# A change to a kernel

A Trainium2 kernel in raw Bass. Each change is traced through the code before it is run; then its result is given, and at the end why.

## The inputs

From the reference program:

~~~python
kernel_name = 'mk_gnn_ffn_d2_gnn_r32_44c3b0'
~~~

The reference program's inputs, by name, type and shape:

~~~text
x: float32 [3125, 256]
src: int32 [53125]
dst: int32 [53125]
edge_attr_64: float32 [53125, 64]
L0_gnn_Wq: float32 [256, 256]
L0_gnn_Wk: float32 [256, 256]
L0_gnn_Wv: float32 [256, 256]
L0_gnn_We: float32 [64, 8]
L0_gnn_Wo: float32 [256, 256]
L0_gnn_bo: float32 [256]
L0_ffn_W1: float32 [256, 1024]
L0_ffn_b1: float32 [1024]
L0_ffn_Wg: float32 [1024, 8]
L0_ffn_bg: float32 [8]
L0_ffn_Wd: float32 [8, 1024, 256]
L0_ffn_bd: float32 [8, 256]
L1_gnn_W1: float32 [256, 256]
L1_gnn_W2: float32 [256, 256]
L1_gnn_b: float32 [256]
L1_ffn_Wr: float32 [256, 8]
L1_ffn_br: float32 [8]
L1_ffn_ln_g: float32 [8, 256]
L1_ffn_ln_b: float32 [8, 256]
L1_ffn_W1: float32 [8, 256, 1024]
L1_ffn_b1: float32 [8, 1024]
L1_ffn_W2: float32 [8, 1024, 256]
L1_ffn_b2: float32 [8, 256]
~~~

## The kernel

This version passes the check below. Parts that the changes do not touch are left out, as marked.

~~~python
from contextlib import ExitStack
import concourse.bass as bass
from concourse import mybir
F32 = mybir.dt.float32
BF16 = mybir.dt.bfloat16
I32 = mybir.dt.int32
ALU = mybir.AluOpType
ACT = mybir.ActivationFunctionType
AX = mybir.AxisListType
N_NODES, D = 3125, 256
N_EDGES, ED = 53125, 64
H, DH = 8, 32
# ... lines 13 to 15 left out
G = 5
NG = T // G
E = 128
# ... lines 19 to 23 left out
GI = 4
NK = J // G
EITER = NK // GI
AHEAD = 2
R = 42
# ... lines 29 to 32 left out
S = 128
# ... lines 34 to 41 left out
class Order:
    def __init__(self, sem):
        self.sem, self.n, self.base = sem, 0, 0
    def link(self, eng, ins):
        ins.then_inc(self.sem, 1)
        self.n += 1
        eng.wait_ge(self.sem, self.base + self.n)
    def turn(self, i, per):
        self.base, self.start, self.per = i * per, self.n, per
    def leave(self, turns):
        assert self.n - self.start == self.per, (self.n - self.start, self.per)
        self.base, self.n = 0, self.start + turns * self.per
def build(nc, x, src, dst, edge_attr_64, L0_gnn_Wq, L0_gnn_Wk, L0_gnn_Wv, L0_gnn_We, L0_gnn_Wo, L0_gnn_bo,
# ... lines 55 to 57 left out
    def sb(ctx, name, shape, dt=F32):
        return ctx.enter_context(nc.sbuf_tensor(name, shape, dt))
    def sb_high(ctx, name, shape, dt=F32):
        return ctx.enter_context(nc.sbuf_tensor(name, shape, dt, side="right"))
    def ps(ctx, name, shape, dt=F32):
        return ctx.enter_context(nc.psum_tensor(name, shape, dt))
    def sem(name):
        return top.enter_context(nc.semaphore(name))
# ... lines 66 to 69 left out
    with top:
# ... lines 71 to 77 left out
        f_rows = dram("f_rows", [N_NODES, D])
# ... lines 79 to 88 left out
        before = sb(top, "before", [E, E])
        ones = sb(top, "ones", [128, 128])
        rank8 = sb(top, "rank8", [P, T, X])
        src_i = sb(top, "src_i", [E, J], I32)
        dst_i = sb(top, "dst_i", [E, J], I32)
        dst_f = sb(top, "dst_f", [E, J])
        same = sb(top, "same", [E, J])
# ... lines 96 to 117 left out
        dve_order = Order(sem("dve_order"))
        act_order = Order(sem("act_order"))
        pool_order = Order(sem("pool_order"))
        s_group = [sem(f"group{n}_gathered") for n in range(NG)]
        GATHER = 16 * G
        carrier = sem("carrier")
# ... lines 124 to 131 left out
        def normalise(v, src_tile, dst_tile):
            v.sem_inc(carrier, 1)
# ... lines 134 to 136 left out
            v.sem_inc(carrier, 1)
# ... lines 138 to 140 left out
            dve_order.link(v, nc.vector.tensor_scalar(variance[:], mean_var[:, :, 1], LN_EPS, None, ALU.add))
# ... lines 142 to 152 left out
        def fetch_turned(tT, psum):
            for b in range(3):
                n = min(4, G * KD - 4 * b)
                last = nc.scalar.activation(tT[:, 4 * b:4 * b + n, :].rearrange("p n c -> p (n c)"),
                                            psum[:, b, 0:n * P], ACT.Copy)
# ... lines 158 to 176 left out
        s_kst = sem("k_stored")
# ... lines 178 to 181 left out
        s_got = [sem(f"rows{g}_gathered") for g in range(GI)]
        qr_ctx = ExitStack()
        qr = sb_high(qr_ctx, "qr", [E, GI, G, D])
        with ExitStack() as st:
# ... lines 186 to 193 left out
            prev_i = sb(st, "prev_i", [E, 1], I32)
# ... lines 195 to 198 left out
            rank_g = sb(st, "rank_g", [NK, G * ET])
            base_f = sb(st, "base_f", [NK, G])
            base_g = sb(st, "base_g", [NK, G], I32)
            base_p = sb(st, "base_p", [NK, G])
            local_g = sb(st, "local_g", [NK, G * E], BF16)
            src_g = sb(st, "src_g", [NK, G * ET], I32)
            src_gf = sb(st, "src_gf", [NK, G * ET])
# ... lines 206 to 213 left out
            dst_hi = sb(st, "dst_hi", [E, J], I32)
# ... lines 215 to 227 left out
            pos_i = sb(st, "pos_i", [P, T], I32)
            psT = ps(st, "psT0", [128, 3, 512])
            psQ = ps(st, "psQ0", [128, 2, 512])
            psR = ps(st, "psR0", [128, 2, 512])
            psP = ps(st, "psP0", [128, 512])
# ... lines 233 to 237 left out
            def _(sp):
# ... lines 239 to 254 left out
                sp.dma_start(src_g[0:NK - 1, :], src[0:(NK - 1) * G * ET].rearrange("(k e) -> k e", k=NK - 1)).then_inc(s_src, 16)
                sp.dma_start(src_g[NK - 1:NK, 0:N_EDGES - (NK - 1) * G * ET],
                             src[(NK - 1) * G * ET:N_EDGES].rearrange("(k e) -> k e", k=1)).then_inc(s_src, 16)
                sp.dma_start(src_i[0:FULL, :], src[0:FULL * J].rearrange("(p j) -> p j", p=FULL)).then_inc(s_srcp, 16)
                sp.dma_start(src_i[FULL:FULL + 1, 0:REST], rest(src)).then_inc(s_srcp, 16)
# ... lines 260 to 262 left out
                sp.dma_start(rank_g[:], ranks[0:ET * J].rearrange("(k e) -> k e", k=NK)).then_inc(s_rankd, 16)
# ... lines 264 to 270 left out
                sp.dma_start(locals_[0:NK * G * E].rearrange("(k e) -> k e", k=NK), local_g[:]).then_inc(s_localst, 16)
                sp.dma_start(locals_[NK * G * E:(NK + 1) * G * E].rearrange("(k e) -> k e", k=1), local_g[NK - 1:NK, :])\
# ... lines 273 to 282 left out
            def _(pool):
# ... lines 284 to 311 left out
                for g in range(AHEAD):
                    for u in range(G):
                        nc.gpsimd.indirect_dma_start(out=qr[:, g, u, :], out_offset=None, in_=q_rows,
                                                     in_offset=bass.IndirectOffsetOnAxis(ap=src_t[:, g, u:u + 1], axis=0))\
                          .then_inc(s_got[g], 16)
                pool.wait_ge(s_pos, 1)
                for t in range(T):
                    if t % G == 0:
                        pool.wait_ge(s_klo, t // G + 1)
                    nc.gpsimd.indirect_dma_start(out=k_rows, out_offset=bass.IndirectOffsetOnAxis(ap=pos_i[:, t:t + 1], axis=0),
                                                 in_=k3[:, t].rearrange("p c d -> p (c d)"), in_offset=None).then_inc(s_kst, 16)
                pool.wait_ge(s_kst, 16 * T)
            @block.scalar
            def _(act):
# ... lines 326 to 340 left out
                def fetch_normed(i):
                    act.wait_ge(s_tr0, i + 1)
                    for b in range(3):
                        n = min(4, G * KD - 4 * b)
                        at = i * G * KD + 4 * b
                        last = nc.scalar.activation(nT[:, at:at + n, :].rearrange("p n c -> p (n c)"), psT[:, b, 0:n * P], ACT.Copy)
                    last.then_inc(s_t0, 1)
                def fetch_queries(i):
                    for t in range(i * G, (i + 1) * G):
                        act.wait_ge(s_q0, t + 1)
                        nc.scalar.activation(x0[:, t, :], psQ[0:P, t % 2, 0:D], ACT.Copy, scale=DH ** -0.5).then_inc(s_q0e, 1)
                def first_part(i):
                    if i >= 2:
                        act.wait_ge(s_krem, i - 1)
                    for u in range(G):
                        act.wait_ge(s_k0, i * G + u + 1)
                        nc.scalar.activation(k_f[:, i % 2, u, :], psQ[0:P, (i * G + u) % 2, 0:D], ACT.Copy)\
                          .then_inc(s_k0e, 1)
                    act.wait_ge(s_k0e, i * G + G + 2)
                    nc.scalar.activation(k3[:, i * G:(i + 1) * G, 0, :], k_f[:, i % 2], ACT.Copy).then_inc(s_khi, 1)
                def middle_part(i):
                    act.wait_ge(s_krem, i + 1)
                    nc.scalar.activation(k3[:, i * G:(i + 1) * G, 1, :], k_r[:, i % 2], ACT.Copy).then_inc(s_kmid, 1)
# ... lines 364 to 379 left out
            def _(pe):
# ... lines 381 to 426 left out
                for u in range(G):
                    last = nc.tensor.transpose(psP[0:ET, u * NK:(u + 1) * NK], src_gf[:, u * ET:(u + 1) * ET], ident[0:NK, 0:NK])
# ... lines 429 to 446 left out
            def _(v):
                link = lambda ins: dve_order.link(v, ins)
# ... lines 449 to 501 left out
                nc.vector.memset(src_g[64:NK, :], 0).then_inc(s_pad, 1)
                nc.vector.memset(src_i[96:E, :], 0).then_inc(s_pad, 1)
                nc.vector.memset(same[:, 0:1], 0.0)
# ... lines 505 to 511 left out
                link(nc.vector.tensor_tensor(same[:, 1:J], dst_f[:, 1:J], dst_f[:, 0:J - 1], ALU.is_equal))
                nc.vector.tensor_tensor(begins[:, 0:1], dst_f[:, 0:1], prev_f[:], ALU.not_equal)
                link(nc.vector.tensor_scalar(begins[:, 1:J], same[:, 1:J], -1.0, 1.0, ALU.mult, ALU.add))
# ... lines 515 to 541 left out
                nc.vector.tensor_tensor(by_tile(local_g)[:, :, 0:ET], by_tile(rank_g), base_p[:].unsqueeze(2).to_broadcast([NK, G, ET]),
# ... lines 543 to 546 left out
                nc.vector.tensor_copy(src_t[0:ET, 0:NK], psP[0:ET, 0:J].rearrange("p (u k) -> p k u", u=G)).then_inc(s_srck, 1)
# ... lines 548 to 570 left out
        with ExitStack() as st:
            we2 = sb(st, "we2", [2 * ED, 2 * H])
            src_s = sb(st, "src_s", [E, GI, G], I32)
# ... lines 574 to 589 left out
            psE = ps(st, "psE1", [128, 2, 512])
            psS = ps(st, "psS1", [128, 2, 512])
            psC = ps(st, "psC1", [128, 512])
            psK = ps(st, "psK1", [128, 3, 512])
# ... lines 594 to 610 left out
            def _(sp):
# ... lines 612 to 614 left out
                def load_ea(i, g, tail):
                    at = bass.ds((i * GI * G + g * G) * ED, G * ED)
# ... lines 617 to 623 left out
                def load_locals(i, g):
                    sp.wait_ge(s_kt, i * GI + g + 2)
                    sp.wait_ge(s_kta, i * GI + g + 2)
                    sp.dma_start(loc[:, (g + 1) % GI, :], locals_[bass.ds((i * GI + g + 1) * G * E, G * E)]
                                 .partition_broadcast(3 * R)).then_inc(s_loc[(g + 1) % GI], 16)
                last_i, last_g = REST // G // GI, REST // G % GI
                with sp.Fori(0, last_i) as i:
# ... lines 631 to 636 left out
                with sp.Fori(last_i + 1, EITER) as i:
# ... lines 638 to 648 left out
            def _(pool):
                def gather(n, g):
                    pool.wait_ge(s_staged, n + g - AHEAD + 1)
                    pool.sem_inc(s_open, 1)
                    for u in range(G):
                        nc.gpsimd.indirect_dma_start(
                            out=qr[:, g, u, :], out_offset=None, in_=q_rows,
                            in_offset=bass.IndirectOffsetOnAxis(ap=src_s[:, g, u:u + 1], axis=0)).then_inc(s_got[g], 16)
                for g in range(AHEAD, GI):
                    gather(0, g)
                with pool.Fori(1, EITER) as i:
                    for g in range(GI):
                        gather(i * GI, g)
                for s in sems0:
                    pool.sem_clear(s)
            @block.scalar
            def _(act):
# ... lines 666 to 670 left out
                def stage(at, g):
                    nc.scalar.activation(src_s[:, g, :], src_t[:, at, :].rearrange("p a u -> p (a u)"), ACT.Copy)\
                      .then_inc(s_staged, 1)
                def k_onehots(slot, k_slot, turn):
                    act.wait_ge(s_loc[slot], 16 * (turn + 1))
                    act.wait_ge(s_kta, turn * GI + slot + GI)
                    act.sem_inc(carrier, 1)
# ... lines 678 to 680 left out
                    act.wait_ge(s_kabs, turn * GI + slot + 1)
                    act.sem_inc(carrier, 1)
# ... lines 683 to 689 left out
                with act.Fori(0, EITER) as i:
                    for g in range(GI):
                        act.wait_ge(s_free, i * GI + g + AHEAD + 1)
                        act.sem_inc(carrier, 1)
                        stage(bass.ds(i * GI + g + AHEAD, 1), (g + AHEAD) % GI)
                        act.wait_ge(s_ead, i * GI + g + 1 + GI)
                        nc.scalar.activation(eaT[:, g, 0:2 * E], psE[:, g % 2, 0:2 * E], ACT.Copy)
                        nc.scalar.activation(eaT[0:ED, g, 2 * E:3 * E], psE[0:ED, g % 2, 2 * E:3 * E], ACT.Copy)\
# ... lines 698 to 700 left out
                        act.sem_inc(carrier, 1)
                        nc.scalar.activation(score[:, :, bass.ds(i * GI * G + g * G, G)].rearrange("p h u -> p u h"),
                                             psS[:, g % 2, 0:G * H].rearrange("p (u h) -> p u h", h=H), ACT.Copy)\
                          .then_inc(s_esk, 1)
                for h in range(H):
                    act.wait_ge(s_dT, h + 1)
                    for c, (a, b) in enumerate(CHUNKS):
                        if b - a < CH:
                            nc.scalar.activation(turned[0:CH, h, 0:c, :].rearrange("t c q -> t (c q)"),
                                                 psK[0:CH, h % 3, 0:c * ET], ACT.Copy)
                            last = nc.scalar.activation(turned[0:b - a, h, c, :], psK[0:b - a, h % 3, c * ET:(c + 1) * ET], ACT.Copy)
                    last.then_inc(s_dk, 1)
            @block.tensor
            def _(pe):
# ... lines 715 to 719 left out
                with pe.Fori(0, EITER) as i:
                    for g in range(GI):
                        _, first = nc.values_load_multi_w_load_instructions(
                            base_i[0:1, bass.ds(i * GI * G + g * G, G)], engines=[mybir.EngineType.PE], min_val=0, max_val=KB - CB)
# ... lines 724 to 734 left out
                        for m, (a, b) in enumerate(BANKS):
                            pe.wait_ge(s_kfree, (i * GI + g) * 3 + m + 1)
                            for u in range(a, b):
                                for c in range(CB):
                                    last = nc.tensor.matmul(psK[:, m, (u - a) * D:(u - a + 1) * D],
                                                            oh_k[:, K_SLOT[g], c, u * E:(u + 1) * E],
                                                            kp[:, bass.ds(first[u] + c, 1), :].rearrange("p a d -> p (a d)"),
# ... lines 742 to 758 left out
                pe.wait_ge(s_free, GI + NK)
# ... lines 760 to 766 left out
            def _(v):
                def k_onehots(slot, k_slot, turn):
                    v.wait_ge(s_loc[slot], 16 * (turn + 1))
# ... lines 770 to 778 left out
                dve_order.link(v, last)
                for n in range(2):
                    dve_order.link(v, nc.vector.tensor_scalar(k_at[:], rank_p[:] if n == 0 else k_at[:], part_of[:, n:n + 1], None, ALU.add))
                dve_order.link(v, nc.vector.tensor_copy(src_f[:], src_i[:]))
                dve_order.link(v, nc.vector.tensor_scalar(lo[:], src_f[:], -float(P // 2), 1.0 / P, ALU.add, ALU.mult))
                dve_order.link(v, nc.vector.tensor_scalar(hi[:], lo[:], MAGIC, None, ALU.add))
                dve_order.link(v, nc.vector.tensor_scalar(hi[:], hi[:], MAGIC, None, ALU.subtract))
                dve_order.link(v, nc.vector.scalar_tensor_tensor(lo[:], hi[:], -float(P), src_f[:], ALU.mult, ALU.add))
                dve_order.link(v, nc.vector.tensor_scalar(k_neg[:], k_at[:], -1.0, None, ALU.mult))
# ... lines 788 to 790 left out
                with v.Fori(0, EITER) as i:
                    for g in range(GI):
                        at = bass.ds(i * GI * G + g * G, G)
# ... lines 794 to 806 left out
                        v.sem_inc(carrier, 1)
# ... lines 808 to 810 left out
                dve_order.link(v, nc.vector.tensor_copy(counts[:, 0, :], psC[0:P, 0:T]))
                dve_order.link(v, nc.vector.tensor_scalar(counts[0:1, 0, 0:1], counts[0:1, 0, 0:1], -float(PADS), None, ALU.add))
# ... lines 813 to 819 left out
        s_next, s_rows, s_cont = sem("next_loaded"), sem("heads_tails"), sem("carry_on_made")
        s_rowsT, s_lr, s_lrT = (sem(n) for n in ("rows_turned", "reach_made", "reach_turned"))
        s_dotz = sem("dots_zeroed")
# ... lines 823 to 825 left out
        s_wv, s_v0, s_v0e = sem("v_w_loaded"), sem("v0_done"), sem("v0_fetched")
        s_dot, s_xback, s_targets, s_m, s_ex, s_sums, s_sumst, s_over = (sem(n) for n in (
            "dots_loaded", "x_back", "targets_ready", "shifted", "exp_done", "sums_ready", "sums_stored", "over_done"))
        with ExitStack() as st:
            fmax = sb(st, "fmax", [E, H, J])
            rmax = sb(st, "rmax", [E, H, J])
            sums = sb(st, "sums", [E, J, H])
            next_i = sb(st, "next_i", [E, 1], I32)
# ... lines 834 to 846 left out
            psV = ps(st, "psV2", [128, 2, 512])
            psR = ps(st, "psR2", [128, 512])
            psL = ps(st, "psL2", [128, 512])
            psO = ps(st, "psO2", [128, 512])
# ... lines 851 to 853 left out
            def _(sp):
                sp.wait_ge(s_dotz, 1)
                for a, b in ((0, 112), (112, ET)):
                    sp.dma_start(dot[a:b], dot_rows.rearrange("h (p j) -> p h j", p=ET)[a:b]).then_inc(s_dot, 16)
                sp.wait_ge(s_next, 1)
                sp.dma_start(next_i[0:FULL - 1, :], dst[0:FULL * J].rearrange("(p j) -> p j", p=FULL)[1:FULL, 0:1],
                             allow_slow_non_contiguous=True).then_inc(s_next, 16)
                sp.dma_start(next_i[FULL - 1:FULL, :], dst[FULL * J:FULL * J + 1].rearrange("(p j) -> p j", p=1),
                             allow_slow_non_contiguous=True).then_inc(s_next, 16)
                sp.wait_ge(s_dot, 32)
                for a, b in HALVES:
                    sp.dma_start(x_sb[a:b], rows_of_tiles(x)[a:b]).then_inc(s_xback, 16)
                sp.dma_start(bo[:], L0_gnn_bo.partition_broadcast(P)).then_inc(s_xback, 16)
                sp.wait_ge(s_sums, 1)
                sp.dma_start(expsum_rows.rearrange("(p j) h -> p (j h)", p=E), sums[:].rearrange("p j h -> p (j h)")).then_inc(s_sumst, 16)
                sp.wait_ge(s_sumst, 16)
            @block.gpsimd
            def _(pool):
                nc.gpsimd.iota(carry_on[:], pattern=[[P, T], [1, P]], base=0, channel_multiplier=0,
                               allow_small_or_imprecise_dtypes=True).then_inc(s_targets, 1)
                for s in sems1:
                    pool.sem_clear(s)
                pool.wait_ge(s_sumst, 16)
                for t in range(G):
                    nc.gpsimd.indirect_dma_start(out=den[:, t, :], out_offset=None, in_=expsum_rows,
                                                 in_offset=bass.IndirectOffsetOnAxis(ap=end_i[:, t:t + 1], axis=0))\
                      .then_inc(s_group[0], 16)
            @block.scalar
            def _(act):
                act.dma_start(w_v[:], L0_gnn_Wv.rearrange("(k p) d -> p k d", p=128)).then_inc(s_wv, 16)
                act.sem_inc(s_v0e, 2)
                for t in range(T):
                    act.wait_ge(s_v0, t + 1)
                    nc.scalar.activation(v_sb[:, t, :], psV[0:P, t % 2, 0:D], ACT.Copy).then_inc(s_v0e, 1)
                for h in range(H):
                    act.wait_ge(s_m, h + 1)
                    nc.scalar.activation(fmax[:, h, :], rmax[:, h, :], ACT.Exp).then_inc(s_ex, 1)
            @block.tensor
            def _(pe):
                pe.wait_ge(s_wv, 16)
                for t in range(T):
                    pe.wait_ge(s_v0e, t + 1)
                    for k in range(KD):
                        last = nc.tensor.matmul(psV[0:P, t % 2, 0:D], nT[:, t * KD + k, :], w_v[:, k, :],
                                                start=(k == 0), stop=(k == KD - 1))
                    last.then_inc(s_v0, 1)
                pe.wait_ge(s_rows, 1)
                for n in range(4):
                    last = nc.tensor.transpose(psR[0:H, n * E:(n + 1) * E], cols[:, n, :], ident[:])
                last.then_inc(s_rowsT, 1)
                pe.wait_ge(s_lr, 1)
                for n in range(2):
                    last = nc.tensor.transpose(psL[:, n * H:(n + 1) * H], ext[:, 2 + n, :], ident[0:H, 0:H])
                last.then_inc(s_lrT, 1)
                pe.wait_ge(s_sums, 1)
                pe.wait_ge(s_cont, 1)
                for t in range(T):
                    last = nc.tensor.matmul(psO[0:P, t * H:(t + 1) * H], carry_on[:, t, :], sums[:, J - 1, :],
                                            start=True, stop=True)
                last.then_inc(s_over, 1)
            @block.vector
            def _(v):
                link = lambda ins: dve_order.link(v, ins)
# ... lines 917 to 921 left out
                nc.vector.tensor_scalar(apart[:, 0:J], same[:], -1.0, BIG, ALU.add, ALU.mult)
# ... lines 923 to 968 left out
                for h in range(H):
                    v.wait_ge(s_ex, h + 1)
                    last = nc.vector.tensor_tensor_scan(sums[:, :, h], same[:], fmax[:, h, :], 0.0, ALU.mult, ALU.add)
# ... lines 972 to 978 left out
        s_w3, s_agg, s_trA, s_tA, s_trB, s_tB, s_o3, s_n3, s_kept3, s_h3, s_ge3, s_lg3, s_lg3e = (sem(n) for n in (
            "w3_loaded", "agg_ready", "agg_turned", "aggT_ready", "n3_turned", "n3T_ready", "o3_done", "n3_ready", "n3_kept",
            "h3_done", "gelu3_done", "logits3_done", "logits3_kept"))
        s_lgT, s_res, s_fold = sem("logits_turned"), sem("residual_ready"), sem("fold_made")
        s_tok = [sem(f"tokens{n}_stored") for n in range(2)]
        HALF = (313, 312)
        with ExitStack() as st:
# ... lines 986 to 995 left out
            psT = ps(st, "psT3", [128, 3, 512])
            psO = ps(st, "psO3", [128, 3 * 512])
            psH = ps(st, "psH3", [128, 2, 512])
            block = st.enter_context(nc.Block())
            @block.sync
            def _(sp):
                sp.dma_start(wo[:], L0_gnn_Wo.rearrange("(k p) d -> p k d", p=128)).then_inc(s_w3, 16)
                sp.dma_start(w1[:], L0_ffn_W1.rearrange("(k p) d -> p k d", p=128)).then_inc(s_w3, 16)
                sp.dma_start(wg[:], L0_ffn_Wg.rearrange("(k p) d -> p k d", p=128)).then_inc(s_w3, 16)
                sp.dma_start(gate_b[:], L0_ffn_bg.partition_broadcast(P)).then_inc(s_w3, 16)
                with sp.Fori(0, NG) as i:
                    sp.wait_ge(s_kept3, i + 1)
                    for a, b in HALVES:
                        sp.dma_start(rows_of_tiles(tok0)[a:b, bass.ds(i * G, G), :], n_sb[a:b, bass.ds(i * G, G), :])\
                          .then_inc(s_tok[0], 16)
                sp.wait_ge(s_w3, 64)
            @block.gpsimd
            def _(pool):
                for t in range(G, T):
                    nc.gpsimd.indirect_dma_start(out=den[:, t, :], out_offset=None, in_=expsum_rows,
                                                 in_offset=bass.IndirectOffsetOnAxis(ap=end_i[:, t:t + 1], axis=0))\
                      .then_inc(s_group[t // G], 16)
            @block.vector
            def _(v):
                def weights(i):
                    tiles = slice(i * G, (i + 1) * G)
                    link = lambda ins: dve_order.link(v, ins)
# ... lines 1023 to 1029 left out
                def weigh(i):
                    tiles = bass.ds(i * G, G)
# ... lines 1032 to 1035 left out
                def update(i):
                    tiles = bass.ds(i * G, G)
                    v.wait_ge(s_o3, i + 1)
                    dve_order.link(v, nc.vector.tensor_tensor(x_sb[:, tiles, :], x_sb[:, tiles, :],
# ... lines 1040 to 1042 left out
                    dve_order.link(v, normalise(v, lambda u: x_sb[:, bass.ds(i * G + u, 1), :].rearrange("p a d -> p (a d)"),
# ... lines 1044 to 1048 left out
                dve_order.link(v, nc.vector.tensor_tensor(fold[:], ident[:, 0:X], ident[:, 32:32 + X], ALU.add))
                dve_order.link(v, nc.vector.tensor_tensor(fold[:], fold[:], ident[:, 64:64 + X], ALU.add))
# ... lines 1051 to 1060 left out
                with v.Fori(1, NG - 1) as i:
                    dve_order.turn(i - 1, update_links)
                    update(i)
                    weigh(i + 1)
                dve_order.leave(NG - 2)
# ... lines 1066 to 1068 left out
            def _(act):
# ... lines 1070 to 1072 left out
                def gelus(i):
                    act.wait_ge(s_trB, i + 2)
                    for u in range(G):
                        for k in range(KD):
                            n = u * KD + k
                            last = nc.scalar.activation(nT[:, k, u * P:(u + 1) * P],
                                                        psT[:, n // 4, (n % 4) * P:(n % 4 + 1) * P], ACT.Copy)
# ... lines 1080 to 1085 left out
                def keep_logits(i):
                    for f in range(2):
                        act.wait_ge(s_lg3, i * 2 + f + 1)
                        act.sem_inc(carrier, 1)
                        nc.scalar.activation(logitsT[:, bass.ds(i * G * P + f * HALF[0], HALF[f])], psH[:, f, 0:HALF[f]], ACT.Copy)\
# ... lines 1091 to 1093 left out
                with act.Fori(0, NG - 1) as i:
# ... lines 1095 to 1100 left out
                nc.scalar.activation(logits[:].rearrange("p t e -> p (t e)"), psO[0:P, 0:T * X], ACT.Copy)
            @block.tensor
            def _(pe):
# ... lines 1104 to 1139 left out
                with pe.Fori(0, NG - 1) as i:
# ... lines 1141 to 1151 left out
        def route(name, picks, n_blocks):
            s_pick, s_cum, s_onehot, s_map, s_iota = (sem(name + n) for n in (
                "_picked", "_counted", "_one_hots", "_mapped", "_iota"))
            with ExitStack() as st:
# ... lines 1156 to 1159 left out
                both = sb(st, name + "both", [P, T, X])
# ... lines 1161 to 1168 left out
                slot_i = sb(st, name + "slot_i", [P, picks, T], I32)
                blk_i = sb(st, name + "blk_i", [P, picks, T], I32)
# ... lines 1171 to 1183 left out
                psM = ps(st, name + "psM", [128, 512])
                b_of = sb(st, name + "b_of", [1, n_blocks, X])
                be_f = sb(st, name + "be_f", [1, n_blocks])
                psN = ps(st, name + "psN", [128, 512])
                block = st.enter_context(nc.Block())
                @block.gpsimd
                def _(pool):
                    nc.gpsimd.iota(step[:], pattern=[[0, X], [S, T]], base=0, channel_multiplier=0,
                                   allow_small_or_imprecise_dtypes=True).then_inc(s_iota, 1)
                    nc.gpsimd.iota(b_of[:], pattern=[[1, n_blocks], [0, X]], base=0, channel_multiplier=0,
                                   allow_small_or_imprecise_dtypes=True).then_inc(s_iota, 1)
                    for row, n in ((row_s, S), (row_b, n_blocks)):
                        nc.gpsimd.iota(row[:], pattern=[[1, n]], base=0, channel_multiplier=0,
                                       allow_small_or_imprecise_dtypes=True).then_inc(s_iota, 1)
                    nc.gpsimd.iota(t_num[:], pattern=[[T, picks], [1, T]], base=0, channel_multiplier=0,
                                   allow_small_or_imprecise_dtypes=True).then_inc(s_iota, 1)
                    nc.gpsimd.iota(spare[:], pattern=[[0, n_blocks // 2], [S, 2]], base=1 + picks * N_NODES, channel_multiplier=1,
                                   allow_small_or_imprecise_dtypes=True).then_inc(s_iota, 1)
                @block.scalar
                def _(act):
                    act.wait_ge(s_pick, 1)
                    nc.scalar.activation(prob[:], work[:], ACT.Exp).then_inc(s_pick, 1)
                @block.tensor
                def _(pe):
                    pe.wait_ge(s_pick, 3)
                    nc.tensor.matmul(psN[0:P, 0:T * X], before[0:P, 0:P], both[:].rearrange("p t e -> p (t e)"), start=True, stop=True)
                    nc.tensor.matmul(psN[0:P, T * X:2 * T * X], ones[0:P, 0:P], both[:].rearrange("p t e -> p (t e)"),
                                     start=True, stop=True).then_inc(s_cum, 1)
                    for k in range(picks):
                        pe.wait_ge(s_onehot, k + 1)
                        for t in range(T):
                            last = nc.tensor.matmul(psM[0:S, 0:2 * n_blocks], in_slot[:, k, t, :],
                                                    named[:, k, t].rearrange("p a b -> p (a b)"),
                                                    start=(k == 0 and t == 0), stop=(k == picks - 1 and t == T - 1))
                    last.then_inc(s_map, 1)
                @block.vector
                def _(v):
                    link = lambda ins: dve_order.link(v, ins)
# ... lines 1222 to 1294 left out
        def experts(name, n_blocks, tok, s_tok, y, W1, W2, b2, own_w1):
            s_w1c, s_x0 = sem(name + "_common_w1"), [sem(f"{name}_rows{n}") for n in range(2)]
            s_w1 = [sem(f"{name}_w1_{n}_loaded") for n in range(2)] if own_w1 else None
            s_w2 = [sem(f"{name}_w2_{n}_loaded") for n in range(2)]
            s_tr, s_xT, s_h, s_ge, s_y, s_ye = (sem(name + n) for n in (
                "_turned", "_xT_ready", "_hidden", "_gelu", "_y_done", "_y_ready"))
            s_yst = [sem(f"{name}_y{n}_stored") for n in range(2)]
            turns = n_blocks // 2
            assert n_blocks == 2 * turns
            with ExitStack() as st:
# ... lines 1305 to 1308 left out
                from_s = [sb(st, f"{name}from_{n}", [S, 1], I32) for n in range(2)]
                to_s = [sb(st, f"{name}to_{n}", [S, 1], I32) for n in range(2)]
# ... lines 1311 to 1314 left out
                psT = ps(st, name + "psT", [128, 2, 512])
                psH = [ps(st, f"{name}psH{n}", [128, C]) for n in range(2)]
                psY = ps(st, name + "psY", [128, 2, 512])
                exp_flat = exp_par[:].rearrange("p e c -> p (e c)")
                npar = KC + 2 * KD
                s_from = sem(name + "_tokens_named")
                block = st.enter_context(nc.Block())
                @block.sync
                def _(sp):
# ... lines 1324 to 1327 left out
                    def load_w1(b, s, at):
                        if own_w1:
                            e = expert_of(at)
                            sp.wait_ge(s_h, b * 2 + 2)
                            sp.dma_start(w1[s][:], W1[bass.ds(e, 1)].rearrange("a (k p) c -> p (a k) c", p=128))\
                              .then_inc(s_w1[s], 16)
                    def load_w2(b, s, at):
                        e = expert_of(at)
                        sp.wait_ge(s_ye, b + 1)
                        sp.dma_start(w2[s][:], W2[bass.ds(e, 1)].rearrange("a (k p) c -> p (a k) c", p=128)).then_inc(s_w2[s], 16)
                        sp.dma_start(b2r[s][:], b2[bass.ds(e, 1), :].to_broadcast([S, D])).then_inc(s_w2[s], 16)
                    load_w1(0, 0, slice(0, 1))
                    with sp.Fori(0, turns - 1) as t:
                        load_w1(t * 2 + 1, 1, bass.ds(t * 2 + 1, 1))
                        load_w2(t * 2, 0, bass.ds(t * 2, 1))
                        load_w1(t * 2 + 2, 0, bass.ds(t * 2 + 2, 1))
                        load_w2(t * 2 + 1, 1, bass.ds(t * 2 + 1, 1))
# ... lines 1345 to 1348 left out
                def _(pool):
                    def load_rows(t, s):
# ... lines 1351 to 1353 left out
                        pool.sem_inc(carrier, 1)
                        nc.gpsimd.indirect_dma_start(out=xr[s][:], out_offset=None, in_=tok,
                                                     in_offset=bass.IndirectOffsetOnAxis(ap=from_s[s][:, 0:1], axis=0))\
                          .then_inc(s_x0[s], 16)
                    def store_rows(t, s):
                        b = t * 2 + s
                        pool.wait_ge(s_ye, b + 3)
                        pool.sem_inc(carrier, 1)
                        nc.gpsimd.indirect_dma_start(out=y, out_offset=bass.IndirectOffsetOnAxis(ap=to_s[s][:, 0:1], axis=0),
                                                     in_=yr[s][:], in_offset=None).then_inc(s_yst[s], 16)
# ... lines 1364 to 1366 left out
                    with pool.Fori(0, turns - 2) as t:
# ... lines 1368 to 1377 left out
                def _(act):
                    act.sem_inc(s_ge, 2)
                    with act.Fori(0, turns) as t:
                        for s in range(2):
                            for m in range(KC):
                                if m % (KC // 2) == 0:
                                    act.wait_ge(s_h, (t * 2 + s) * 2 + 5 + m // (KC // 2))
                                last = nc.scalar.activation(hT[s][:, m, :], psH[s][:, m * 128:(m + 1) * 128], ACT.Gelu,
                                                            bias=par[s][:, m:m + 1] if own_w1 else b1_0[:, m:m + 1])
                            last.then_inc(s_ge, 1)
                @block.tensor
                def _(pe):
                    def turn(t, s):
                        pe.wait_ge(s_x0[s], (t + 1) * 16)
                        for k in range(KD):
                            last = nc.tensor.transpose(psT[:, s, k * 128:(k + 1) * 128], xr[s][:, k * 128:(k + 1) * 128], ident[:])
                        last.then_inc(s_tr, 1)
# ... lines 1395 to 1418 left out
                    turn(0, 0)
                    turn(0, 1)
# ... lines 1421 to 1423 left out
                    with pe.Fori(0, turns - 1) as t:
                        hidden(t, 1)
                        turn(t + 1, 0)
                        output(t, 0)
                        hidden(t + 1, 0)
                        turn(t + 1, 1)
# ... lines 1430 to 1434 left out
                def _(v):
                    def fetch_rows(t, s, order):
                        b = t * 2 + s
                        if own_w1:
                            e = v.value_load(block_e[0:1, order], min_val=0, max_val=X - 1)
                            v.wait_ge(s_ge, b + 1)
                            v.sem_inc(carrier, 1)
                            dve_order.link(v, nc.vector.tensor_copy(par[s][:], exp_flat[:, bass.ds(e * npar, npar)]))
# ... lines 1443 to 1451 left out
                    def fetch_output(t, s, order, slot_used=True):
# ... lines 1453 to 1455 left out
                        v.sem_inc(carrier, 1)
                        dve_order.link(v, nc.vector.tensor_copy(to_s[s][:], to_i[:, order]))
# ... lines 1458 to 1471 left out
                    with v.Fori(1, turns - 1) as t:
                        dve_order.turn(t - 1, 4 if own_w1 else 2)
                        for s in range(2):
                            fetch_rows(t + 1, s, bass.ds(t * 2 + s + 2, 1))
                            name_tokens(s, bass.ds(t * 2 + s + 4, 1))
                            fetch_output(t, s, bass.ds(t * 2 + s, 1))
                    dve_order.leave(turns - 2)
# ... lines 1479 to 1482 left out
        s_yt = [sem(f"outputs{n}_loaded") for n in range(NG)]
        s_n6, s_f6, s_f6st = sem("n6_ready"), sem("f6_ready"), sem("f6_stored")
        with ExitStack() as st:
# ... lines 1486 to 1492 left out
            def _(v):
                link = lambda ins: dve_order.link(v, ins)
# ... lines 1495 to 1498 left out
                                                              ALU.mult, ALU.add)
                    link(last)
                    for t in range(i * G, (i + 1) * G):
                        last = nc.vector.bn_stats(stats6[:, t, :], x_sb[:, t, :])
                    link(last)
                    for t in range(i * G, (i + 1) * G):
                        last = nc.vector.bn_aggr(mv6[:, t, :], stats6[:, t, :])
                    link(last)
                link(nc.vector.tensor_scalar(sq6[:], mv6[:, :, 1], LN_EPS, None, ALU.add))
                inverse_root(v, inv_dev6[:], sq6[:], root_t[:])
                for i in range(NG):
                    for t in range(i * G, (i + 1) * G):
                        last = nc.vector.tensor_scalar(n_sb[:, t, :], x_sb[:, t, :], mv6[:, t, 0:1], inv_dev6[:, t:t + 1],
                                                       ALU.subtract, ALU.mult)
                    last.then_inc(s_n6, 1)
                v.wait_ge(s_n6, NG)
            @block.scalar
            def _(act):
                for i in range(NG):
                    act.wait_ge(s_n6, i + 1)
                    for t in range(i * G, (i + 1) * G):
                        last = nc.scalar.activation(yt[:, t, :], n_sb[:, t, :], ACT.Copy, scale=rsq_deg[:, t:t + 1])
                    last.then_inc(s_f6, 1)
            @block.sync
            def _(sp):
                for i in range(NG):
                    tiles = slice(i * G, (i + 1) * G)
                    for a, b in HALVES:
                        sp.dma_start(yt[a:b, tiles, :], rows_of_tiles(y0[1:1 + N_NODES])[a:b, tiles, :]).then_inc(s_yt[i], 16)
                with sp.Fori(0, NG) as i:
                    sp.wait_ge(s_f6, i + 1)
                    for a, b in HALVES:
# ... lines 1531 to 1594 stand in the diff
        s_w8, s_b8, s_bd, s_g8, s_tr8, s_t8, s_e8, s_ef, s_n8, s_tr8n, s_t8n, s_lg8, s_lg8e = (sem(n) for n in (
            "w8_loaded", "bias8_loaded", "joined8", "g8_ready", "sums8_turned", "sums8T_ready", "e8_done",
            "e8_fetched", "n8_ready", "n8_turned", "n8T_ready", "logits8_done", "logits8_kept"))
        s_br, s_own, s_inv = sem("router_bias_loaded"), sem("own_norm_done"), sem("own_deviations_ready")
        with ExitStack() as st:
            wg1 = sb(st, "wg1", [128, KD, D])
            wg2 = sb(st, "wg2", [128, KD, D])
            wr = sb(st, "wr", [128, KD, X])
            bn = sb(st, "bn", [P, D])
            gr_rows = sb(st, "gr", [E, T, D])
            gr = gr_rows[0:P]
            tile_s = sb(st, "tile_s", [P, G, D])
            tile_q = sb(st, "tile_q", [P, G, D])
            tN = sb(st, "tN8", [128, G * KD, P])
            stats8 = sb(st, "stats8", [P, T, 6])
            emb_mv = sb(st, "emb_mv", [P, T, 2])
            x_mv = sb(st, "x_mv", [P, T, 2])
            sq = sb(st, "sq", [P, T])
            inv_len = sb(st, "inv_len", [P, T])
            inv_dev = sb(st, "inv_dev", [P, T])
            inv_own = sb(st, "inv_own", [P, T])
            tS = sb(st, "tS8", [128, G * KD, P])
            tQ = sb(st, "tQ8", [128, G * KD, P])
            psT = ps(st, "psT8", [128, 3, 512])
            psO = ps(st, "psO8", [128, 3 * 512])
            psG = ps(st, "psG8", [128, 512])
            block = st.enter_context(nc.Block())
            @block.sync
            def _(sp):
                sp.dma_start(wg1[:], L1_gnn_W1.rearrange("(k p) d -> p k d", p=128)).then_inc(s_w8, 16)
                sp.dma_start(wg2[:], L1_gnn_W2.rearrange("(k p) d -> p k d", p=128)).then_inc(s_w8, 16)
                sp.dma_start(wr[:], L1_ffn_Wr.rearrange("(k p) d -> p k d", p=128)).then_inc(s_w8, 16)
                sp.dma_start(bn[:], L1_gnn_b.partition_broadcast(P)).then_inc(s_b8, 16)
                sp.dma_start(gate_b[:], L1_ffn_br.partition_broadcast(P)).then_inc(s_br, 16)
                sp.wait_ge(s_w8, 48)
                sp.wait_ge(s_b8, 16)
                sp.wait_ge(s_br, 16)
                for i in range(NG):
                    if i <= NG // 2:
                        sp.wait_ge(s_own, i + 1)
                    else:
                        sp.wait_ge(s_inv, i - NG // 2 + 1)
                    for a, b in HALVES:
                        sp.dma_start(rows_of_tiles(tok1)[a:b, i * G:(i + 1) * G, :], n_sb[a:b, i * G:(i + 1) * G, :])\
                          .then_inc(s_tok[1], 16)
            @block.gpsimd
            def _(pool):
                for t in range(T):
                    nc.gpsimd.indirect_dma_start(out=gr_rows[:, t, :], out_offset=None, in_=run_rows,
                                                 in_offset=bass.IndirectOffsetOnAxis(ap=end_i[:, t:t + 1], axis=0))\
                      .then_inc(s_group[t // G], 16)
            @block.vector
            def _(v):
                link = lambda ins: dve_order.link(v, ins)
# ... lines 1649 to 1745 left out
            def _(act):
# ... lines 1747 to 1750 left out
                def own_norm(i):
                    act.wait_ge(s_n8, i + 1)
                    act.wait_ge(s_inv, 1)
                    for t in range(i * G, (i + 1) * G):
                        last = nc.scalar.activation(n_sb[:, t, :], gr[:, t, :], ACT.Copy, scale=inv_own[:, t:t + 1])
                    last.then_inc(s_own, 1)
                def keep_logits(i):
# ... lines 1758 to 1760 left out
                    nc.scalar.activation(logits[:, i * G:(i + 1) * G, :].rearrange("p u e -> p (u e)"), psG[0:P, 0:G * X], ACT.Copy)\
                      .then_inc(s_lg8e, 1)
                with act.Fori(0, NG) as i:
# ... lines 1764 to 1771 left out
            def _(pe):
# ... lines 1773 to 1796 left out
                for i in range(NG):
                    pe.wait_ge(s_ef, i + 1)
                    for u in range(G):
                        last = nc.tensor.matmul(psO[0:P, u * D:(u + 1) * D],
                                                carry_on[:, i * G + u, :], acc[:, GI - 1, G - 1, :], start=True, stop=True)
# ... lines 1802 to 1806 left out
                with pe.Fori(1, NG - 1) as i:
# ... lines 1808 to 1815 left out
        s_o11, s_out = sem("o11_ready"), sem("out_stored")
        with ExitStack() as st:
# ... lines 1818 to 1820 left out
            def _(v):
                for i in range(NG):
                    v.wait_ge(s_yt[i], 32 + 64)
                    for k in range(2):
                        for t in range(i * G, (i + 1) * G):
                            last = nc.vector.scalar_tensor_tensor(x_sb[:, t, :], yt[:, k, t, :], gate[:, k, t:t + 1], x_sb[:, t, :],
                                                                  ALU.mult, ALU.add)
                        if k == 0:
                            dve_order.link(v, last)
                    last.then_inc(s_o11, 1)
            @block.sync
            def _(sp):
                for i in range(NG):
                    tiles = slice(i * G, (i + 1) * G)
                    for k in range(2):
                        for a, b in HALVES:
                            sp.dma_start(yt[a:b, k, tiles, :], rows_of_tiles(y1[1 + k * N_NODES:1 + (k + 1) * N_NODES])[a:b, tiles, :])\
                              .then_inc(s_yt[i], 16)
                with sp.Fori(0, NG) as i:
                    sp.wait_ge(s_o11, i + 1)
                    for a, b in HALVES:
                        sp.dma_start(rows_of_tiles(out)[a:b, bass.ds(i * G, G), :], x_sb[a:b, bass.ds(i * G, G), :]).then_inc(s_out, 16)
                sp.wait_ge(s_out, 32 * NG)
# ... lines 1844 to 1861 left out
~~~

## The check

Each version is built for the chip and then run in the instruction-level simulator with its race detector on. The run must end, and the outputs must be finite and agree with the reference within bounds. A version can fail by a data race, a semaphore race, a deadlock, NaN or inf, wrong values, a read of memory that it has not written, or a refusal by the build. The simulator fills memory that was never written with NaN and refuses most reads of bytes that still belong to an earlier tile. The race detector takes semaphore waits and drains, with what follows from them, as order. Queue order serves between TensorE's matmuls and transposes, except in the row-tile case below; on another engine it does not order a compute instruction's write after an earlier compute instruction's read, whatever the distance. It also counts as data races, when nothing orders them, two engines on one PSUM bank and 32-partition quadrant, reads included; two matmuls from different row tiles of one tiling mode into one bank and quadrant; and two Pool instructions in which different Q7 cores both read or both write the same 16 partitions, the cores being counted from each operand's start partition. A wait on an engine's compute instruction covers its earlier compute instructions. Most reads of SBUF or PSUM bytes last written under another tensor's name are refused, padding included.

## Change 1, to the kernel above

~~~diff
--- before.py
+++ after.py
@@ -1531,64 +1531,60 @@
                         sp.dma_start(rows_of_tiles(f_rows)[a:b, bass.ds(i * G, G), :], yt[a:b, bass.ds(i * G, G), :])\
                           .then_inc(s_f6st, 16)
                 sp.wait_ge(s_f6st, 32 * NG)
-        s_st7, s_free7, s_acc, s_accst, s_accfree = (sem(n) for n in (
-            "indices7_staged", "rows7_free", "sums7_ready", "sums7_stored", "sums7_free"))
+        s_acc, s_kept7, s_accst, s_accfree = (sem(n) for n in (
+            "sums7_ready", "sums7_kept", "sums7_stored", "sums7_free"))
         s_got7 = [sem(f"rows7_{g}_gathered") for g in range(GI)]
         acc_ctx = ExitStack()
         acc = sb(acc_ctx, "acc7", [E, GI, G, D])
         with ExitStack() as st:
-            src_s = sb(st, "src_s7", [E, GI, G], I32)
             fr = sb(st, "fr", [E, GI, G, D])
+            psA = ps(st, "psA7", [128, 2, 3 * 512])
             block = st.enter_context(nc.Block())
-            @block.scalar
-            def _(act):
-                with act.Fori(0, EITER) as i:
-                    for g in range(GI):
-                        act.wait_ge(s_free7, i * GI + g + 1)
-                        act.sem_inc(carrier, 1)
-                        nc.scalar.activation(src_s[:, g, :], src_i[:, bass.ds(i * GI * G + g * G, G)], ACT.Copy).then_inc(s_st7, 1)
+            def sums(n, u):
+                return psA[:, n % 2, u * D:(u + 1) * D]
             @block.gpsimd
             def _(pool):
-                with pool.Fori(0, EITER) as i:
-                    for g in range(GI):
-                        pool.wait_ge(s_st7, i * GI + g + 1)
-                        pool.sem_inc(carrier, 1)
-                        for u in range(G):
-                            nc.gpsimd.indirect_dma_start(out=fr[:, g, u, :], out_offset=None, in_=f_rows,
-                                                         in_offset=bass.IndirectOffsetOnAxis(ap=src_s[:, g, u:u + 1], axis=0))\
-                              .then_inc(s_got7[g], 16)
+                for n in range(NK):
+                    if n >= GI:
+                        pool.wait_ge(s_acc, n - GI + 2)
+                    for u in range(G):
+                        nc.gpsimd.indirect_dma_start(out=fr[:, n % GI, u, :], out_offset=None, in_=f_rows,
+                                                     in_offset=bass.IndirectOffsetOnAxis(ap=src_i[:, n * G + u:n * G + u + 1], axis=0))\
+                          .then_inc(s_got7[n % GI], 16)
             @block.vector
             def _(v):
-                dve_order.link(v, nc.vector.memset(acc[:, GI - 1, G - 1, :], 0.0))
-                v.sem_inc(s_free7, GI)
-                v.sem_inc(s_acc, 1)
+                nc.vector.memset(sums(GI - 1, G - 1), 0.0).then_inc(s_acc, 1)
                 with v.Fori(0, EITER) as i:
                     dve_order.turn(i, GI * (G - 1))
                     for g in range(GI):
                         v.wait_ge(s_got7[g], (i + 1) * G * 16)
-                        v.wait_ge(s_accfree, i * GI + g + 1)
-                        if g:
-                            v.wait_ge(s_acc, i * GI + g)
-                        else:
-                            v.wait_ge(s_acc, i * GI + 1)
+                        v.wait_ge(s_kept7, i * GI + g + 1)
+                        v.wait_ge(s_acc, i * GI + g + 1)
                         for u in range(G):
-                            n = g * G + u - 1
-                            ins = nc.vector.scalar_tensor_tensor(acc[:, g, u, :], acc[:, n // G % GI, n % G, :],
-                                                                 same[:, bass.ds(i * GI * G + g * G + u, 1)], fr[:, g, u, :],
-                                                                 ALU.mult, ALU.add)
+                            prev = sums(g, u - 1) if u else sums(g + 1, G - 1)
+                            ins = nc.vector.scalar_tensor_tensor(sums(g, u), prev, same[:, bass.ds(i * GI * G + g * G + u, 1)],
+                                                                 fr[:, g, u, :], ALU.mult, ALU.add)
                             if u < G - 1:
                                 dve_order.link(v, ins)
                         ins.then_inc(s_acc, 1)
-                        v.wait_ge(s_acc, i * GI + g + 2)
-                        v.sem_inc(s_free7, 1)
                 dve_order.leave(EITER)
+                v.wait_ge(s_acc, NK + 1)
+            @block.scalar
+            def _(act):
+                act.sem_inc(s_kept7, 2)
+                with act.Fori(0, EITER) as i:
+                    for g in range(GI):
+                        act.wait_ge(s_accfree, i * GI + g + 1)
+                        act.wait_ge(s_acc, i * GI + g + 2)
+                        nc.scalar.activation(acc[:, g].rearrange("p u d -> p (u d)"), psA[:, g % 2, 0:G * D], ACT.Copy)\
+                          .then_inc(s_kept7, 1)
             @block.sync
             def _(sp):
                 sp.sem_inc(s_accfree, GI)
                 to = run_rows.rearrange("(p j) d -> p j d", p=E)
                 with sp.Fori(0, EITER) as i:
                     for g in range(GI):
-                        sp.wait_ge(s_acc, i * GI + g + 2)
+                        sp.wait_ge(s_kept7, i * GI + g + 3)
                         sp.dma_start(to[:, bass.ds(i * GI * G + g * G, G), :], acc[:, g]).then_inc(s_accst, 16)
                         sp.wait_ge(s_accst, (i * GI + g + 1) * 16)
                         sp.sem_inc(s_accfree, 1)
~~~

### Trace

1. Hunks in order.
- Semaphores: `s_st7` and `s_free7` go, `s_kept7` comes.
- Tiles: `src_s7` goes; `psA7`, `[128, 2, 3 * 512]` fp32 in PSUM, comes.
- The scalar block that staged indices goes.
- `sums(n, u)` names `psA[:, n % 2, u * D:(u + 1) * D]`.
- Pool: unrolled over `range(NK)`, gathers indexed straight from `src_i`, gated on `s_acc`.
- Vector: running sums now read and write `psA`; the seed memset goes to `sums(3, 4)`; waits on `s_kept7` and `s_acc`.
- Scalar: a new copy of a finished group from `psA` to `acc`, gated on `s_accfree` and `s_acc`.
- Sync: the store waits for `s_kept7` instead of `s_acc`.

2. Sizes. `N_EDGES` = 53125 over 128 partitions needs at least 416 columns. `NK = J // G` and `EITER = NK // GI` suggest J = 420, hence NK = 84 and EITER = 21, although the line for J is left out. `psA` takes 2 × 6144 = 12288 bytes, that is 6 of 8 banks. Each half has 3 banks: u = 0, 1 in its first, u = 2, 3 in its second, u = 4 in its third. A D-wide slot is 1 KiB and never crosses a bank. `0:G * D` is 1280 of 1536 elements. It fits if no outer PSUM tile takes more than two banks; those printed belong to per-stage stacks.

3. Are the operands legal? `scalar_tensor_tensor(sums(g, u), prev, same[...], fr[...])` has one tensor input in PSUM (`prev`) and one in SBUF (`fr`), with `same` a pointer scalar. The Trainium skill's PSUM page permits one PSUM tensor input, and pointer scalars do not count. The output is fp32, 4 bytes. The ScalarE copy reads fp32 PSUM into SBUF. The gather touches only SBUF and DRAM. All operands start at partition 0.

4. Pool gathers. For n = 0..3 there is no wait; the `fr` slots are fresh. For n = 4, `pool.wait_ge(s_acc, 2)`: the memset gives 1 and group 0 gives 2, so group 0 has finished reading slot 0. For n = 83 the wait is 81, meaning group 79 done, which is the last user of slot 3. Does `s_got7[g]` mix two flights? Group n + 4 starts only after group n was consumed, which required all 80 of its counts. `v.wait_ge(s_got7[g], (i + 1) * G * 16)` is therefore exact.

5. `src_i` as offset operand: its rows come from the two `sp.dma_start(src_i[...])` and from `memset(src_i[96:E, :], 0)` in an earlier block, under this same name. The removed staging copied from this tile too. Every offset column is written.

6. Seeding and order on VectorE. The memset writes `sums(3, 4)`: half 1, third bank. At n = 0, u = 0, `prev = sums(g + 1, G - 1)` = `sums(1, 4)`, the same bytes. `v.wait_ge(s_acc, 1)` covers it. For n = 1, `prev` = `sums(2, 4)`: half 0, slot 4, group 0's last result, behind `s_acc >= 2`. Parity at g = 3 gives `sums(4, 4)` in half 0, group 2's result; g = 0 on the next trip gives half 1, group 3's. The values are right. Links per trip: GI × (G − 1) = 16, which matches `turn`.

7. Reuse of a half. Group n waits for `s_kept7 >= n + 1`. ScalarE begins with 2 and adds 1 per kept group, so this means n − 1 keeps, groups 0 to n − 2. Group 2 waits for 3, so group 0 has been copied before half 0 is rewritten. Writes against the copy's read are ordered for the group two back.

8. Is group n − 1's copy also kept apart from group n? The copy of group 0 waits `act.wait_ge(s_accfree, 1)`, already met by `sp.sem_inc(s_accfree, GI)`, and `act.wait_ge(s_acc, 2)`. It then reads `psA[:, 0, 0:1280]`, banks 0, 1 and 2 of half 0 on all four quadrants.
Group 1 on VectorE waits `s_got7[1] >= 80`, `s_kept7 >= 2` (met by the initial increment alone) and `s_acc >= 2`. Its first instruction reads `prev = sums(2, 4)` = `psA[:, 0, 1024:1280]`, third bank of half 0.
Both instructions are released by the same value of `s_acc`. Neither waits for the other: VectorE's `s_kept7 >= 2` says nothing of keep 0, and ScalarE's `s_acc >= 2` precedes group 1. They are two engines reading one bank and quadrant with no order between them. The PSUM page says such reads collide too, with wrong data for the readers, and the check counts reads.

9. Does it hold on other trips? At n = 42, VectorE needs `s_kept7 >= 43`, that is keeps up to group 40, and reads slot 4 of group 41. ScalarE's copy of group 41 waits for `s_acc >= 43`, the same value VectorE's u = 0 waits for. The pattern repeats to n = 83. After u = 0, VectorE moves entirely into the other half, so only that carry read overlaps. `s_accfree` could delay ScalarE but never place it before the carry read by a rule.

10. Remaining places. The store of group n waits for `s_kept7 >= n + 3`, which is 2 + (n + 1), so its copy is complete. It frees `acc` via `s_accfree`, and the copy of group n + 4 waits for n + 5, which is 4 plus n + 1 stores. There is no cycle: VectorE n needs keep n − 2, keep n − 2 needs store n − 6, and that needs keep n − 6. `s_kept7` is raised by ScalarE only, and `s_acc` by VectorE only. Final `s_acc` is 85 = `NK + 1`.

11. Weighing. Values, counts and reuse of halves agree. The carry read at u = 0 against the ScalarE copy of the previous group is unordered on every trip, first at n = 1, in half 0's third bank. Since the detector judges by order, not timing, it should report it on every schedule. The forecast is a data race of the PSUM bank kind.

Verdict before the run: it fails with a data race (chance of passing: 4 in 100).

### Result

The version failed with a data race.

~~~text
PsumBankConflict: PSUM bank conflict (core 0): DVE READ(psA7) and the earlier Activation READ(psA7) both use PSUM bank 2, partitions 0-31, and nothing orders them: the earlier instruction is Activation instruction #1194 and engine DVE is only synchronized with Activation instructions through #1193.
Prior Instruction I-6982 : ACT Activation wait:S[sums7_ready]>=R[Activation_tmp_6979] out=[dt.float32@acc7_set:[[5120, 128], [1, 1280]]] in=[dt.float32@psA7_set:[[3072, 128], [1, 1280]], 0, 1, 0] func=ActivationFunctionType.Copy  update:S[sums7_kept]++1
Current Instruction I-6812 : DVE TensorScalarPtr out=[dt.float32@psA7_set+1536:[[3072, 128], [1, 256]]] in=[dt.float32@psA7_set+1024:[[3072, 128], [1, 256]], dt.float32@same_set:R[DVE_tmp_6817][[420, 128], [1, 1]], dt.float32@fr_set+1280:[[5120, 128], [1, 256]]] op0=AluOpType.mult reverse0=False op1=AluOpType.add reverse1=False apply_transpose=False is_tensor_scalar_addr=False is_scalar_tensor_tensor=True is_tensor_tensor_scan=False negate_second_output=False  update:S[dve_order]++1
~~~

## Trying a fix

Step 8 found it: the DVE line's input psA7+1024 with output +1536 and fr+1280 is group 1's carry read, and the Activation reading 1280 elements is group 0's copy; both use PSUM bank 2. VectorE must wait for keep n - 1, not only keep n - 2.

~~~diff
--- before.py
+++ after.py
@@ -1559,5 +1559,5 @@
                     for g in range(GI):
                         v.wait_ge(s_got7[g], (i + 1) * G * 16)
-                        v.wait_ge(s_kept7, i * GI + g + 1)
+                        v.wait_ge(s_kept7, i * GI + g + 2)
                         v.wait_ge(s_acc, i * GI + g + 1)
                         for u in range(G):
~~~

Group n now waits for 2 + n, so the copy of group n - 1 ends before its carry read; group 0 still passes on the initial 2. The copy of group n waits for `s_acc` at n + 2, after every access of group n. No cycle arises: keep n - 1 needs only group n - 1 and store n - 5. Overlap of copy and sums is given up. The remaining risk is a hidden second fault downstream. Chance of passing: 91 in 100.

The patched version passed the check.

The pass confirms that keep n - 1 before group n cures the fault; the patched version was not run on a chip. The wait gives more order than needed: only the carry read had to avoid the copy, yet now all of group n waits, so the two halves of `psA` no longer let copy and sums overlap. "group 1's carry read" and "group 0's copy" assume the first trip; the operands in the message fix only g = 1 and g = 0.

## Why change 1 failed

Reads by two engines of one PSUM bank and 32-partition quadrant need an order even though neither changes a byte. The check and the message state this, and the Trainium skill's PSUM page gives it for silicon: such reads raise `PSUM_COLLISION` and mostly return wrong data, so overlapping reads would harm a chip run (not run). Before the change the running sums lay in `acc`, in SBUF, where VectorE's carry read could share a group with the store's read, and no bank rule applied.

The trace in hindsight. The forecast was right. Step 8 decided it: it found the carry read and the copy released by the same `s_acc` value, and named the bank. Steps 9 and 10, on the other trips and on the absence of a cycle, hold too. Step 2 took J = 420 from a left-out line; the stride 420 of `same` in the message bears it out. Its PSUM fit also leaned on unseen tiles, and that this build got as far as simulation settles it. Step 5's "Every offset column is written" rests on the unprinted `FULL` and `REST`; the patched version, which gathers from the same `src_i` columns and passed, supports it.

To carry over. When a running sum moves into PSUM and another engine evacuates finished groups, check the carry read across the group boundary as well as the writes: reads by two engines of one bank and quadrant need an order, and double buffering does not separate a carry that is read from the half being copied.
